# A change to a kernel

A Trainium2 kernel in Tile. Each change is traced through the code before it is run; then its result is given, and at the end why.

## The inputs

From the reference program:

~~~python
kernel_name = 'mk_cond_resid_d4_seqx_r4_21c2b9'
~~~

The reference program's inputs, by name, type and shape:

~~~text
x: float32 [8, 256, 512]
cond_2048: float32 [8, 512]
L0_cond_Wq: float32 [256, 256]
L0_cond_Wo: float32 [256, 256]
L1_cond_W_emb: float32 [512, 1024]
L1_cond_b_emb: float32 [1024]
L1_cond_g_norm: float32 [512]
L1_cond_W_qkv: float32 [512, 1536]
L1_cond_g_q: float32 [32]
L1_cond_g_k: float32 [32]
L1_cond_W_out: float32 [512, 512]
L2_cond_coupling: float32 [512, 512]
L2_cond_bias: float32 [512]
L3_cond_W_ih: float32 [512, 1536]
L3_cond_W_hh: float32 [512, 1536]
L3_cond_b_ih: float32 [1536]
L3_cond_b_hh: float32 [1536]
~~~

## The kernel

This version passes the check below.

~~~python
import math
from contextlib import ExitStack
import concourse.bass as bass
from concourse import mybir
from concourse.masks import make_identity
from concourse._compat import with_exitstack
F32 = mybir.dt.float32
AF = mybir.ActivationFunctionType
ALU = mybir.AluOpType
AX = mybir.AxisListType
PSUM = bass.MemoryType.PSUM
P = 128
B, T, D = 8, 256, 512
NJ = D // P
def attention(ctx, tc, cst, x, cond, wqT, woT, w_emb, b_emb, g_norm, w_qkv, g_q, g_k, w_out, follow):
    nc = tc.nc
    ident = cst["ident"]
    condT = cst["condT"]
    NEG = 1e30
    EPS = 1e-6
    DH = 32
    SC = 1.0 / math.sqrt(DH)
    U = 8
    wp = ctx.enter_context(tc.tile_pool(name="a_w", bufs=1))
    big = ctx.enter_context(tc.tile_pool(name="a_big", bufs=1))
    two = ctx.enter_context(tc.tile_pool(name="a_two", bufs=2))
    sm = ctx.enter_context(tc.tile_pool(name="a_sm", bufs=6))
    first = ExitStack()
    fone = first.enter_context(tc.tile_pool(name="a_fone", bufs=1, side="right"))
    ftwo = first.enter_context(tc.tile_pool(name="a_ftwo", bufs=2, side="right"))
    ps_s = ctx.enter_context(tc.tile_pool(name="a_ps_s", bufs=6, space=PSUM))
    ps_c = ctx.enter_context(tc.tile_pool(name="a_ps_c", bufs=1, space=PSUM))
    def bank(shape, name):
        return ps_s.tile(shape, F32, tag="s", name=name)
    def line(name):
        return sm.tile([P, D], F32, tag="line", name=name, bufs=6)
    dram = ctx.enter_context(tc.tile_pool(name="a_dram", bufs=1, space=bass.MemoryType.DRAM))
    x2d = {}
    xs, mks = {}, {}
    def load(b):
        xs[b] = two.tile([P, 2, D], F32, tag="x", name=f"x_{b}", bufs=4)
        nc.sync.dma_start(xs[b], x[b].rearrange("(k p) t -> p k t", p=P))
        mks[b] = fone.tile([P, D], F32, tag="mk", name=f"mk_{b}", bufs=2)
        nc.sync.dma_start(mks[b], cond[b].partition_broadcast(P))
    wq_sb = fone.tile([P, 2, 256], F32, name="wq_sb")
    with tc.manual_schedule():
        nc.sync.dma_start(wq_sb, wqT.rearrange("(k p) e -> p k e", p=P))
        load(0)
        cst["rest"]()
        vec = wp.tile([12, P], F32, name="vec")
        nc.sync.dma_start(vec[0:8, :], b_emb.rearrange("(f p) -> f p", p=P))
        nc.sync.dma_start(vec[8:12, :], g_norm.rearrange("(f p) -> f p", p=P))
        gq_sb = wp.tile([P, 1], F32, name="gq_sb")
        gk_sb = wp.tile([P, 1], F32, name="gk_sb")
        for i in range(4):
            nc.sync.dma_start(gq_sb[32 * i : 32 * i + 32, :], g_q.unsqueeze(1))
            nc.sync.dma_start(gk_sb[32 * i : 32 * i + 32, :], g_k.unsqueeze(1))
        wemb = [
            two.tile([P, 2 * D], F32, tag=tag, name=f"wemb_{k}", bufs=bufs)
            for k, (tag, bufs) in enumerate((("qT", 1), ("kT", 1), ("vt", 2), ("vt", 2)))
        ]
        for k in range(NJ):
            nc.sync.dma_start(wemb[k], w_emb[k * P : (k + 1) * P, :])
        load(1)
        wo_sb = fone.tile([P, 2, 256], F32, name="wo_sb")
        nc.sync.dma_start(wo_sb, woT.rearrange("(k p) e -> p k e", p=P))
        wqkv_sb = wp.tile([P, NJ, 3 * D], F32, name="wqkv_sb")
        nc.sync.dma_start(wqkv_sb, w_qkv.rearrange("(k p) f -> p k f", p=P))
        wout_sb = wp.tile([P, NJ, D], F32, name="wout_sb")
        nc.sync.dma_start(wout_sb, w_out.rearrange("(k p) f -> p k f", p=P))
    gqs = wp.tile([P, 1], F32, name="gqs")
    mhalf = wp.tile([P, 16], F32, name="mhalf")
    nc.vector.memset(mhalf, -0.5)
    ones = wp.tile([P, P], F32, name="ones")
    nc.vector.memset(ones, 1.0)
    negT = wp.tile([P, NJ, B], F32, name="negT")
    nc.vector.tensor_scalar(negT, condT, NEG, -NEG, ALU.mult, ALU.add)
    mxp0 = [fone.tile([P, NJ, P], F32, name=f"mxp0_{i}") for i in range(2)]
    mxp1 = wp.tile([P, 2, P], F32, name="mxp1")
    for t in (*mxp0, mxp1):
        nc.vector.memset(t, 0.0)
    G = wp.tile([P, NJ, B], F32, name="G")
    shift = wp.tile([P, NJ, B], F32, name="shift")
    vecT = wp.tile([P, 12], F32, name="vecT")
    ssT = wp.tile([P, 8, B], F32, name="ssT")
    def modulation():
        nc.vector.tensor_scalar_mul(gqs, gq_sb, SC)
        pv = bank([P, 28], "pvs")
        nc.tensor.transpose(pv, cst["vecs"], ident[0:28, 0:28])
        nc.vector.tensor_copy(cst["vecS"], pv)
        pv = bank([P, 12], "pv")
        nc.tensor.transpose(pv, vec, ident[0:12, 0:12])
        nc.vector.tensor_copy(vecT, pv)
        pe = bank([P, 8, B], "pe")
        for f in range(8):
            for k in range(NJ):
                nc.tensor.matmul(
                    pe[:, f, :],
                    lhsT=wemb[k][:, f * P : (f + 1) * P],
                    rhs=condT[:, k, :],
                    start=(k == 0),
                    stop=(k == NJ - 1),
                )
        nc.vector.tensor_tensor(ssT, pe, vecT[:, 0:8].unsqueeze(2).to_broadcast([P, 8, B]), ALU.add)
        nc.vector.tensor_scalar_add(G, ssT[:, 0:NJ, :], 1.0)
        nc.vector.tensor_tensor(G, G, vecT[:, 8:12].unsqueeze(2).to_broadcast([P, NJ, B]), ALU.mult)
        nc.vector.tensor_copy(shift, ssT[:, NJ:8, :])
        for c in range(NJ):
            nc.vector.tensor_add(wout_sb[:, c, c * P : (c + 1) * P], wout_sb[:, c, c * P : (c + 1) * P], ident)
    def values(pc, half, v, exs):
        for k in range(2 * len(exs)):
            for h in range(4):
                nc.tensor.matmul(
                    pc[32 * h : 32 * h + 32, half, :],
                    lhsT=v(k, h) if half == 0 else ones[:, 0:DH],
                    rhs=exs[k // 2][h][:, k % 2, :],
                    start=(k == 0),
                    stop=(k == 2 * len(exs) - 1),
                )
    def weigh(pc, out, n):
        r = sm.tile([P, 256], F32, tag="r", name=f"r_{n}", bufs=2)
        nc.vector.reciprocal(r, pc[:, 1, :])
        nc.vector.tensor_mul(out, pc[:, 0, :], r)
    qms, qtoks, means, scs, bcs, pc0s, ctxTs = {}, {}, {}, {}, {}, {}, {}
    def project(b, e):
        if e == 0:
            qms[b] = ftwo.tile([P, 2, D], F32, tag="qm", name=f"qm_{b}")
            qtoks[b] = ftwo.tile([P, NJ, 256], F32, tag="qtok", name=f"qtok_{b}")
        ps = bank([P, D], f"psq_{b}_{e}")
        for k in range(2):
            nc.tensor.matmul(
                ps, lhsT=wq_sb[:, k, e * P : (e + 1) * P], rhs=xs[b][:, k, :], start=(k == 0), stop=(k == 1)
            )
        nc.vector.tensor_mul(qms[b][:, e, :], ps, mks[b])
        qt = line(f"qt_{b}_{e}")
        means[b, e] = sm.tile([P, 1], F32, tag="mean", name=f"mean_{b}_{e}")
        nc.scalar.activation(qt, ps, AF.Identity, accum_out=means[b, e])
        nc.gpsimd.tensor_scalar_mul(means[b, e], means[b, e], -1.0 / D)
        return qt
    def project_out(b, e, qt):
        pt = bank([P, NJ, P], f"ptq_{b}_{e}")
        for c in range(NJ):
            nc.tensor.transpose(pt[:, c, :], qt[:, c * P : (c + 1) * P], ident)
        nc.scalar.copy(qtoks[b][:, :, e * P : (e + 1) * P], pt)
    def scores0(b, e, kc):
        qm = qms[b]
        ss = [bank([P, D], f"s0_{b}_{e}_{kc}_{h}") for h in range(4)]
        for h in range(4):
            r = 32 * h
            nc.tensor.matmul(
                ss[h], lhsT=qm[r : r + 32, e, kc * P : (kc + 1) * P], rhs=qm[r : r + 32, e, :], start=True, stop=True
            )
        sc = ftwo.tile([P, 4, D], F32, tag="sc", name=f"sc_{b}_{e}_{kc}", bufs=6)
        for h in range(4):
            nc.scalar.copy(sc[:, h, :], ss[h])
        scs[b, e, kc] = sc
    def maxima0(b, e, qc):
        nc.vector.tensor_reduce(
            mxp0[e].rearrange("p q (h i) -> p q h i", i=32)[:, qc, :, 0], scs[b, e, qc], AX.X, ALU.max
        )
    def rows0(b, e):
        pt = bank([P, NJ, P], f"pm0_{b}_{e}")
        for qc in range(NJ):
            nc.tensor.transpose(pt[:, qc, :], mxp0[e][:, qc, :], ident)
        mrow = ftwo.tile([P, D], F32, tag="mrow", name=f"mrow0_{b}_{e}", bufs=1)
        nc.scalar.copy(mrow, pt.rearrange("p q n -> p (q n)"))
        bc = bcs[b, e] = ftwo.tile([P, 4, D], F32, tag="bc", name=f"bc_{b}_{e}")
        row = dram.tile([4, D], F32, tag="row", name=f"row_{b}_{e}", bufs=2)
        nc.sync.dma_start(row, mrow.rearrange("(h i) n -> h i n", i=32)[:, 0, :])
        nc.sync.dma_start(bc, row.rearrange("h n -> (h n)").partition_broadcast(P).rearrange("p (h n) -> p h n", h=4))
    def weights0(b, e, kc):
        sc = scs[b, e, kc]
        nc.vector.tensor_sub(sc, sc, bcs[b, e])
        nc.scalar.activation(sc, sc, AF.Exp, bias=negT[:, kc, b : b + 1], scale=SC)
    def values0(b, e, kc):
        if kc == 0:
            if e == 0:
                ctxTs[b] = fone.tile([P, 2, D], F32, tag="ctxT", name=f"ctxT_{b}")
            pc0s[b, e] = [ps_c.tile([P, D], F32, tag=f"c{i}", name=f"pc0_{b}_{e}_{i}") for i in range(2)]
        sc = scs.pop((b, e, kc))
        for half in range(2):
            for h in range(4):
                o = e * P + h * DH
                nc.tensor.matmul(
                    pc0s[b, e][half][32 * h : 32 * h + 32, :],
                    lhsT=qtoks[b][:, kc, o : o + DH] if half == 0 else ones[:, 0:DH],
                    rhs=sc[:, h, :],
                    start=(kc == 0),
                    stop=(kc == NJ - 1),
                )
    def weigh0(b, e):
        fill = ftwo.tile([P, D], F32, tag="fill", name=f"fill_{b}_{e}", bufs=1)
        nc.gpsimd.tensor_scalar(fill, mks[b], -1.0, means[b, e], ALU.add, ALU.mult)
        cx = ctxTs[b][:, e, :]
        pv, pn = pc0s[b, e]
        for i in range(2):
            t = slice(256 * i, 256 * i + 256)
            r = sm.tile([P, 256], F32, tag="r", name=f"r_0_{b}_{e}_{i}", bufs=2)
            nc.vector.reciprocal(r, pn[:, t])
            nc.vector.scalar_tensor_tensor(cx[:, t], r, 1e30, pv[:, t], ALU.min, ALU.mult)
        nc.gpsimd.tensor_tensor(cx, cx, mks[b], ALU.mult)
        nc.gpsimd.tensor_tensor(cx, cx, fill, ALU.add)
    def masked_out(b):
        for m in range(2):
            ps = bank([P, D], f"pso_{b}_{m}")
            for k in range(2):
                nc.tensor.matmul(
                    ps, lhsT=wo_sb[:, k, m * P : (m + 1) * P], rhs=ctxTs[b][:, k, :], start=(k == 0), stop=(k == 1)
                )
            nc.vector.tensor_add(xs[b][:, m, :], ps, xs[b][:, m, :])
    xhs, xnTs, qTs, kTs, vts, mrows1, exs1, oTs = {}, {}, {}, {}, {}, {}, {}, {}
    def normalize(b):
        ss = sm.tile([P, 2], F32, tag="ss", name=f"ss_{b}")
        xh = [line(f"xh_{b}_{m}") for m in range(2)]
        for m in range(2):
            nc.scalar.activation(xh[m], xs[b][:, m, :], AF.Square, accum_out=ss[:, m : m + 1])
        rr = sm.tile([P, 2], F32, tag="rr", name=f"rr_{b}")
        nc.gpsimd.tensor_scalar(rr, ss, 1.0 / D, EPS, ALU.mult, ALU.add)
        nc.gpsimd.tensor_tensor(rr, rr, mhalf[:, 0:2], ALU.pow)
        for m in range(2):
            nc.scalar.activation(xh[m], xs[b][:, m, :], AF.Copy, scale=rr[:, m : m + 1])
        xhs[b] = xh
    def modulate(b):
        xnT = xnTs[b] = big.tile([P, NJ, 256], F32, tag="xnT", name=f"xnT_{b}")
        xh = xhs[b]
        for c2 in range(2):
            pt = bank([P, 2, 256], f"ptx_{b}_{c2}")
            for i in range(2):
                c = 2 * c2 + i
                for m in range(2):
                    nc.tensor.transpose(pt[:, i, m * P : (m + 1) * P], xh[m][:, c * P : (c + 1) * P], ident)
            for i in range(2):
                c = 2 * c2 + i
                nc.scalar.activation(
                    xnT[:, c, :], pt[:, i, :], AF.Identity, bias=shift[:, c, b : b + 1], scale=G[:, c, b : b + 1]
                )
    def qkv(b, part, m):
        n = f"{b}_{m}_{part}"
        ps = bank([P, D], f"psqkv_{n}")
        for c in range(NJ):
            nc.tensor.matmul(
                ps,
                lhsT=xnTs[b][:, c, m * P : (m + 1) * P],
                rhs=wqkv_sb[:, c, part * D : (part + 1) * D],
                start=(c == 0),
                stop=(c == NJ - 1),
            )
        if part == 2:
            if m == 0:
                vts[b] = two.tile([P, 2, D], F32, tag="vt", name=f"vt_{b}", bufs=2)
            nc.scalar.copy(vts[b][:, m, :], ps)
            return None
        sq = line(f"sq_{n}")
        nc.scalar.activation(sq, ps, AF.Square)
        qr = line(f"qr_{n}")
        nc.scalar.copy(qr, ps)
        return sq, qr
    def qkv_norm(b, part, m, sq, qr):
        n = f"{b}_{m}_{part}"
        s16 = sm.tile([P, 16], F32, tag="s16", name=f"s16_{n}")
        nc.vector.tensor_reduce(s16, sq.rearrange("p (h d) -> p h d", d=DH), AX.X, ALU.add)
        r16 = sm.tile([P, 16], F32, tag="r16", name=f"r16_{n}")
        nc.gpsimd.tensor_scalar(r16, s16, 1.0 / DH, EPS, ALU.mult, ALU.add)
        nc.gpsimd.tensor_tensor(r16, r16, mhalf[:, 0:16], ALU.pow)
        nc.gpsimd.tensor_tensor(
            qr.rearrange("p (h d) -> p h d", d=DH),
            qr.rearrange("p (h d) -> p h d", d=DH),
            r16.unsqueeze(2).to_broadcast([P, 16, DH]),
            ALU.mult,
        )
    def qkv_out(b, part, m, qr):
        pt = bank([P, NJ, P], f"ptqk_{b}_{m}_{part}")
        for c in range(NJ):
            nc.tensor.transpose(pt[:, c, :], qr[:, c * P : (c + 1) * P], ident)
        ts, tag, g = ((qTs, "qT", gqs), (kTs, "kT", gk_sb))[part]
        if m == 0:
            ts[b] = two.tile([P, NJ, 256], F32, tag=tag, name=f"{tag}_{b}", bufs=1)
        nc.scalar.activation(ts[b][:, :, m * P : (m + 1) * P], pt, AF.Copy, scale=g)
    def maxima1(b, c):
        qT, kT = qTs[b], kTs[b]
        ss = [bank([P, 2, 256], f"n1_{b}_{c}_{h}") for h in range(4)]
        for qc in range(2):
            for h in range(4):
                r = 32 * h
                nc.tensor.matmul(
                    ss[h][:, qc, :],
                    lhsT=qT[r : r + 32, c, qc * P : (qc + 1) * P],
                    rhs=kT[r : r + 32, c, :],
                    start=True,
                    stop=True,
                )
        for h in range(4):
            nc.vector.tensor_reduce(mxp1[:, :, 32 * h], ss[h], AX.X, ALU.max)
    def rows1(b, c):
        pt = bank([P, 2, P], f"pm1_{b}_{c}")
        for qc in range(2):
            nc.tensor.transpose(pt[:, qc, :], mxp1[:, qc, :], ident)
        mrows1[b, c] = two.tile([P, 256], F32, tag="mrow1", name=f"mrow1_{b}_{c}")
        nc.scalar.activation(mrows1[b, c], pt.rearrange("p q n -> p (q n)"), AF.Copy, scale=-1.0)
    def weights1(b, c):
        qT, kT, mrow = qTs[b], kTs[b], mrows1[b, c]
        ss = [bank([P, 2, 256], f"s1_{b}_{c}_{h}") for h in range(4)]
        for i in range(2):
            for h in range(4):
                r = 32 * h
                nc.tensor.matmul(
                    ss[h][:, i, :],
                    lhsT=kT[r : r + 32, c, i * P : (i + 1) * P],
                    rhs=qT[r : r + 32, c, :],
                    start=True,
                    stop=False,
                )
            for h in range(4):
                r = 32 * h
                nc.tensor.matmul(
                    ss[h][:, i, :], lhsT=ones[r : r + 1, :], rhs=mrow[r : r + 1, :], start=False, stop=True
                )
        exs1[b, c] = []
        for h in range(4):
            ex = sm.tile([P, 2, 256], F32, tag="ex1", name=f"ex1_{b}_{c}_{h}", bufs=4)
            nc.scalar.activation(ex, ss[h], AF.Exp)
            exs1[b, c].append(ex)
    def values1(b, c):
        if c == 0:
            oTs[b] = big.tile([P, NJ, 256], F32, tag="oT", name=f"oT_{b}")
        pc = bank([P, 2, 256], f"pc1_{b}_{c}")
        for half in range(2):
            values(pc, half, lambda k, h: vts[b][:, k, c * P + h * DH : c * P + (h + 1) * DH], [exs1[b, c]])
        weigh(pc, oTs[b][:, c, :], f"1_{b}_{c}")
    def modulated_out(b, m):
        n = f"{b}_{m}"
        ps = bank([P, D], f"psx2_{n}")
        for c in range(NJ):
            nc.tensor.matmul(
                ps, lhsT=oTs[b][:, c, m * P : (m + 1) * P], rhs=wout_sb[:, c, :], start=(c == 0), stop=(c == NJ - 1)
            )
        x2 = line(f"x2_{n}")
        nc.vector.tensor_tensor(
            x2.rearrange("p (m j i) -> p j m i", j=NJ, m=NJ),
            ps.rearrange("p (j m i) -> p j m i", j=NJ, m=NJ),
            xs[b][:, m, :].rearrange("p (j m i) -> p j m i", j=NJ, m=NJ),
            ALU.add,
        )
        return x2
    def modulated_turn(b, m, x2):
        pt = bank([P, NJ, P], f"ptx2_{b}_{m}")
        for j in range(NJ):
            nc.tensor.transpose(pt[:, j, :], x2[:, j * P : (j + 1) * P], ident)
        if "x2T" in cst:
            nc.scalar.copy(cst["x2T"][:, :, b, m * P : (m + 1) * P], pt)
            return
        o = line(f"x2o_{b}_{m}")
        nc.scalar.copy(o, pt.rearrange("p j n -> p (j n)"))
        x2d[b, m] = dram.tile([P, D], F32, name=f"x2d_{b}_{m}")
        nc.sync.dma_start(x2d[b, m], o)
    PARTS = ((2, 0), (2, 1), (1, 0), (1, 1), (0, 0), (0, 1))
    norms, parts, HEADS, OUT = [], {}, [], []
    for b in range(B):
        per = 2 if b >= B - 2 else 1
        norms.append(U * b + U + (2 if b == B - 1 else 3))
        start = norms[b] + (2 if b != B - 2 else 3)
        for i, part in enumerate(PARTS):
            parts.setdefault(start + i // per, []).append((b, *part))
        HEADS.append(start + len(PARTS) // per)
        OUT.append(HEADS[b] + 6)
    def at(g, rel, n=1):
        b, r = divmod(g - rel, U)
        return (b, r) if 0 <= b < B and r < n else None
    def heads(g, rel):
        for b in range(B):
            if 0 <= g - HEADS[b] - rel < NJ:
                return b, g - HEADS[b] - rel
        return None
    left = {}
    def leave(kind):
        for key in [k for k in left if k[0] == kind]:
            yield *key[1:], left.pop(key)
    with tc.manual_schedule():
        for g in range(-5, OUT[-1] + 3):
            for a in leave("qt"):
                project_out(*a)
            if g == OUT[-1] + 2:
                cst["soon"]()
            for a in leave("x2"):
                modulated_turn(*a)
            if g - 1 in norms:
                modulate(norms.index(g - 1))
            if a := at(g, 2, U):
                values0(a[0], a[1] // 4, a[1] % 4)
            if a := at(g, -4, U):
                scores0(a[0], a[1] // 4, a[1] % 4)
            if a := at(g, 1, U):
                weights0(a[0], a[1] // 4, a[1] % 4)
            for a in leave("qkv"):
                qkv_out(*a)
            if a := at(g, -5, 2):
                left["qt", a[0], a[1]] = project(*a)
            if a := at(g, U + 2):
                masked_out(a[0])
            if g == 4:
                modulation()
            if g in norms:
                normalize(norms.index(g))
            made = [(part, qkv(*part)) for part in parts.get(g, ())]
            for b in range(B):
                if g - OUT[b] in (0, 1):
                    left["x2", b, g - OUT[b]] = modulated_out(b, g - OUT[b])
            if a := heads(g, 1):
                rows1(*a)
            if a := heads(g, 0):
                maxima1(*a)
            if a := at(g, -4, U):
                maxima0(a[0], a[1] // 4, a[1] % 4)
            for part, lines in made:
                if lines:
                    qkv_norm(*part, *lines)
                    left["qkv", *part] = lines[1]
            if a2 := heads(g, 2):
                values1(*a2)
            if a2 := heads(g, 1):
                weights1(*a2)
            if (a2 := at(g, 2, U)) and a2[1] % 4 == 3:
                weigh0(a2[0], a2[1] // 4)
            if a and a[1] % 4 == 3:
                rows0(a[0], a[1] // 4)
            if (a2 := at(g, -7)) and a2[0] > 1:
                load(a2[0])
            if g == U * B + 2:
                first.close()
                follow()
                for (b, m), d in x2d.items():
                    nc.sync.dma_start(
                        cst["x2T"][:, :, b, m * P : (m + 1) * P], d.rearrange("p (j n) -> p j n", j=NJ)
                    )
def scan_weights(pool, nc, cT, w_ih, w_hh):
    tiles = []
    for name, w in (("cT", cT), ("wih", w_ih), ("whh", w_hh)):
        t = pool.tile([P, NJ, w.shape[1]], F32, name=f"{name}_sb")
        for j in range(NJ):
            nc.sync.dma_start(t[32 * j : 32 * j + 32], w.rearrange("(j m i) n -> j i m n", j=NJ, m=NJ)[j])
        tiles.append(t if w.shape[1] == D else t.rearrange("p m (g n) -> p m g n", n=D))
    return tiles
def scans(ctx, tc, cst, bias, b_ih, b_hh, x2T, out):
    nc = tc.nc
    condS = cst["condS"]
    DT, EPSL, ALPHA, BETA, CLAMP = 0.01, 0.08, 0.7, 0.8, 20.0
    A1, A2, A6 = 0.5 * DT, DT, DT / 6.0
    OFF = ALPHA / BETA
    aE = A1 * EPSL
    LM = aE * BETA
    IC = (A1, A1, A2, A6)
    LIN = (1.0 + A1, A1, A2, 1.0 / 3.0 + A6)
    CUB = tuple(c / 3.0 for c in IC)
    WP = (
        -A1,
        -A1 + A1 * LM,
        -A2 + A2 * LM * (1.0 - LM),
        -A6 + A6 * 2.0 * LM * (1.0 - LM + LM * LM),
    )
    EQ = (
        (),
        (1.0 - A1 * aE,),
        (1.0 + A2 * LM * aE, -A2 * aE),
        (
            -1.0 / 3.0 - A6 * 2.0 * LM * LM * aE,
            1.0 / 3.0 + A6 * 2.0 * LM * aE,
            2.0 / 3.0 - A6 * 2.0 * aE,
        ),
    )
    PP = 1.0 - A6 * EPSL * BETA * (
        1.0 + 2.0 * (1.0 - LM) + 2.0 * (1.0 - LM + LM * LM) + 1.0 - 2.0 * LM * (1.0 - LM + LM * LM)
    )
    PQ = (
        A6 * EPSL * (1.0 - BETA * (2.0 * aE - 2.0 * LM * aE + 2.0 * LM * LM * aE)),
        A6 * EPSL * (2.0 - BETA * (2.0 * aE - 2.0 * LM * aE)),
        A6 * EPSL * (2.0 - BETA * 2.0 * aE),
        A6 * EPSL,
    )
    wp = ctx.enter_context(tc.tile_pool(name="s_w", bufs=1))
    st = ctx.enter_context(tc.tile_pool(name="s_st", bufs=3))
    tmp = ctx.enter_context(tc.tile_pool(name="s_tmp", bufs=3))
    chp = ctx.enter_context(tc.tile_pool(name="s_ch", bufs=4))
    two = ctx.enter_context(tc.tile_pool(name="s_two", bufs=2))
    psp = ctx.enter_context(tc.tile_pool(name="s_ps", bufs=1, space=PSUM))
    def rows(j):
        return slice(32 * j, 32 * j + 32)
    cT_sb, wih_sb, whh_sb = cst["weights"]
    vecT = cst["vecS"]
    US = (A1, A1, A2, A6)
    stt = nc.vector.scalar_tensor_tensor
    TS = 4
    LAG = 2 * TS - 1
    US_CH = 16
    HM = NJ // 2
    us, x3T = {}, {}
    def tanh_half(src, half, n):
        tT = tmp.tile([P, HM, B], F32, tag=f"tT{half}", name=f"tT{half}_{n}")
        nc.scalar.activation(tT, src[:, half * HM : (half + 1) * HM, :], AF.Tanh)
        return tT
    q, tT = condS, cst["tanh"]
    ic_ps = [psp.tile([P, P], F32, name=f"ic{i}") for i in range(2)]
    for t in ic_ps:
        nc.vector.memset(t, 0.0)
    ubias = wp.tile([P, 4, NJ], F32, name="ubias")
    for s in range(4):
        nc.vector.tensor_scalar(ubias[:, s, :], vecT[:, 0:NJ], US[s], -US[s] * OFF, ALU.mult, ALU.add)
    p = st.tile([P, NJ, B], F32, tag="p", name="p_init")
    nc.vector.tensor_scalar_add(p, condS, -OFF)
    W = tmp.tile([P, 5, NJ, B], F32, tag="W", name="W_init")
    for s in range(4):
        stt(W[:, s], p, WP[s], ubias[:, s, :].unsqueeze(2).to_broadcast([P, NJ, B]), ALU.mult, ALU.add)
    nc.vector.tensor_scalar_mul(W[:, 4], p, PP)
    for s in range(4):
        stt(W[:, s], x2T[:, :, :, 0], US[s], W[:, s], ALU.mult, ALU.add)
    pg_ps = psp.tile([P, P], F32, name="pg")
    gi_ps = psp.tile([P, 3, P], F32, name="gi")
    idle_ps = psp.tile([P, P], F32, name="idle")
    hqs = psp.tile([P, 2, NJ, B], F32, name="hqs")
    sqmm = psp.tile([P, 2, 2, NJ, B], F32, name="sqmm")
    own = psp.tile([P, 8, NJ, B], F32, name="own")
    tr, nn1, tn, hm = (own[:, i] for i in range(4))
    pgt = own[:, 4:8].rearrange("p m a b -> p m (a b)")
    hzs = [wp.tile([P, NJ, 120], F32, name=f"hz{i}") for i in range(3)]
    gbias = wp.tile([P, 12, 32], F32, name="gbias")
    gis = [wp.tile([P, 16, 32], F32, name=f"gis{i}") for i in range(3)]
    def gru_init(part):
        if part < 3:
            nc.gpsimd.memset(hzs[part], 0.0)
        if part == 3:
            nc.gpsimd.tensor_copy(state3(hzs[0]), condS.unsqueeze(2).to_broadcast([P, NJ, 3, B]))
        if part in (4, 5, 6):
            nc.gpsimd.tensor_copy(
                gis[part - 4][:, 8:12, :], vecT[:, NJ + 20 : NJ + 24].unsqueeze(2).to_broadcast([P, 4, 32])
            )
        if part in (7, 8, 9):
            g = 4 * (part - 7)
            nc.gpsimd.tensor_copy(
                gbias[:, g : g + 4, :], vecT[:, NJ + g : NJ + g + 4].unsqueeze(2).to_broadcast([P, 4, 32])
            )
        if part in (7, 8):
            nc.gpsimd.tensor_tensor(
                gbias[:, g : g + 4, :],
                gbias[:, g : g + 4, :],
                vecT[:, NJ + 12 + g : NJ + 16 + g].unsqueeze(2).to_broadcast([P, 4, 32]),
                ALU.add,
            )
    def state3(hz):
        return hz.rearrange("p k (g x) -> p k g x", x=40)[:, :, :, 0:B]
    def drive(c, s, m):
        if (s, m) == (0, 0):
            us[c] = two.tile([P, US_CH, 4, NJ, B], F32, tag="us", name=f"us_{c}")
        nc.scalar.activation(
            us[c][:, :, s, m, :].rearrange("p t b -> p b t"),
            x2T[:, m, :, c * US_CH : (c + 1) * US_CH],
            AF.Identity,
            bias=ubias[:, s, m : m + 1],
            scale=US[s],
        )
    def scaled(x, coefs):
        c = tmp.tile([P, 4, NJ, B], F32, tag="cx", name="cx", bufs=4)[:, 0 : len(coefs)]
        for i, f in enumerate(coefs):
            nc.scalar.activation(c[:, i], x, AF.Copy, scale=f)
        return c
    def linear_p(t, pt):
        x = tmp.tile([P, 5, NJ, B], F32, tag="W", name=f"W_{t}")
        c = scaled(pt, WP)
        nc.gpsimd.tensor_tensor(x[:, 0:4], c, us[t // US_CH][:, t % US_CH], ALU.add)
        nc.scalar.activation(x[:, 4], pt, AF.Copy, scale=PP)
        return x
    def take(i, x):
        c = scaled(x, [EQ[s][i] for s in range(i + 1, 4)] + [PQ[i]])
        nc.gpsimd.tensor_tensor(W[:, i + 1 : 5], W[:, i + 1 : 5], c, ALU.add)
    def coupling(tT, ps):
        for k in range(NJ):
            for j in range(NJ):
                nc.tensor.matmul(
                    ps[32 * j : 32 * j + B, :],
                    lhsT=tT[k // HM][:, k % HM, :],
                    rhs=cT_sb[:, k, j * P : (j + 1) * P],
                    start=(k == 0),
                    stop=(k == NJ - 1),
                )
    INPUTS = (((0, 0, 3), (1, 0, 1)), ((1, 1, 3), (2, 0, 2)), ((2, 2, 3), (3, 0, 3)), ())
    def input_gates(c, part):
        for k, g0, g1 in INPUTS[part]:
            for j in range(NJ):
                nc.tensor.matmul(
                    gi_ps[rows(j), g0:g1, :],
                    lhsT=x3T[c][:, k, :],
                    rhs=wih_sb[:, k, g0:g1, j * P : (j + 1) * P],
                    start=(k == 0),
                    stop=(k == NJ - 1),
                )
    def input_gate_out(c, g):
        x = tmp.tile([P, NJ, 32], F32, tag="git", name=f"git_{c}_{g}", bufs=2)
        nc.vector.transpose(x.rearrange("p m n -> p (m n)"), gi_ps[:, g, :])
        d = 4 * g if g < 2 else 12
        nc.gpsimd.tensor_tensor(gis[c % 3][:, d : d + 4, :], x, gbias[:, 4 * g : 4 * g + 4, :], ALU.add)
    FILL = ((), ((0, 0, 2),), ((0, 2, 3), (1, 0, 3), (2, 0, 1)), ((2, 1, 3), (3, 0, 3)))
    def gru_products(tau, s):
        for k, g0, g1 in FILL[s]:
            for g in range(g0, g1):
                for j in range(NJ):
                    nc.tensor.matmul(
                        pg_ps[rows(j), :],
                        lhsT=hzs[tau % 3][:, k, 32 * g : 32 * g + 32],
                        rhs=whh_sb[:, k, g, j * P : (j + 1) * P],
                        start=((k, g) == (0, 0)),
                        stop=((k, g) == (NJ - 1, 2)),
                    )
    gru = {}
    def of_step(tau):
        return slice(B * (tau % TS), B * (tau % TS) + B)
    def gru_1(tau):
        nc.vector.transpose(pgt.rearrange("p m n -> p (m n)"), pg_ps)
        v = tmp.tile([P, 12, B], F32, tag="v", name=f"v_{tau}", bufs=2)
        nc.vector.tensor_add(
            v.rearrange("p (g m) b -> p g m b", m=NJ),
            pgt.rearrange("p m (g b) -> p g m b", b=B)[:, 0:3],
            gis[tau // TS % 3].rearrange("p (g m) n -> p g m n", m=NJ)[:, 0:3, :, of_step(tau)],
        )
        nc.scalar.activation(tr, v[:, 0:4, :], AF.Tanh, scale=0.5)
        tz = tmp.tile([P, NJ, B], F32, tag="tz", name=f"tz_{tau}", bufs=2)
        nc.scalar.activation(tz, v[:, 4:8, :], AF.Tanh, scale=0.5)
        z = tmp.tile([P, NJ, B], F32, tag="z", name=f"z_{tau}", bufs=2)
        nc.gpsimd.tensor_scalar(z, tz, 0.5, 0.5, ALU.mult, ALU.add)
        zh = tmp.tile([P, NJ, B], F32, tag="zh", name=f"zh_{tau}", bufs=2)
        nc.gpsimd.tensor_tensor(zh, z, hzs[tau % 3][:, :, 0:B], ALU.mult)
        z1 = tmp.tile([P, NJ, B], F32, tag="z1", name=f"z1_{tau}", bufs=2)
        nc.gpsimd.tensor_scalar(z1, tz, -0.5, 0.5, ALU.mult, ALU.add)
        gru.update(v=v, zh=zh, z1=z1)
    def gru_2(tau):
        stt(nn1, tr, 1.0, gru["v"][:, 8:12, :], ALU.add, ALU.mult)
        nn = tmp.tile([P, NJ, B], F32, tag="nn", name=f"nn_{tau}", bufs=2)
        stt(nn, nn1, 0.5, gis[tau // TS % 3][:, 12:16, of_step(tau)], ALU.mult, ALU.add)
        nc.scalar.activation(tn, nn, AF.Tanh)
    def gru_3():
        nc.vector.tensor_mul(hm, tn, gru["z1"])
    def gru_4(tau):
        hz = hzs[(tau + 1) % 3]
        nc.vector.tensor_tensor(
            state3(hz),
            hm.unsqueeze(2).to_broadcast([P, NJ, 3, B]),
            gru["zh"].unsqueeze(2).to_broadcast([P, NJ, 3, B]),
            ALU.add,
        )
        x = x3T[tau // TS][:, :, of_step(tau)]
        nc.gpsimd.tensor_tensor(x, x, hz[:, :, 0:B], ALU.add)
    def write_out(c):
        o = two.tile([P, NJ, 32], F32, tag="o", name=f"o_{c}")
        nc.vector.transpose(o.rearrange("p m n -> p (m n)"), x3T[c].rearrange("p m n -> p (m n)"))
        for j in range(NJ):
            nc.sync.dma_start(
                out[:, c * TS : (c + 1) * TS, j * P : (j + 1) * P].rearrange("b t n -> t b n"),
                o[rows(j)].rearrange("p m n -> p (m n)"),
            )
    def keep_warm(rounds):
        for k in range(rounds):
            for j in range(NJ):
                nc.tensor.matmul(
                    idle_ps[32 * j : 32 * j + B, :],
                    lhsT=condS[:, k, :],
                    rhs=cT_sb[:, k, j * P : (j + 1) * P],
                    start=True,
                    stop=True,
                )
    with tc.manual_schedule():
        made = []
        for t in range(T + LAG + 1):
            osc = t < T
            tau = t - LAG
            prod, cell = 0 <= tau < T, 1 <= tau <= T
            inp = TS <= t < T + TS
            c, part = t // TS - 1, t % TS
            if osc:
                if t % TS == 0:
                    x3T[t // TS] = chp.tile([P, NJ, 32], F32, tag="x3T", name=f"x3T_{t // TS}")
                qs = q
            for s in range(4):
                n = f"{t}_{s}"
                ic = ic_ps[s % 2]
                if osc:
                    coupling(tT, ic)
                if inp and s == 0:
                    input_gates(c, part)
                if t < T + LAG and (not prod or s == 0) and not (inp and s == 0 and INPUTS[part]):
                    keep_warm(2)
                if not osc and t < T + LAG and s == 3:
                    keep_warm(2)
                if osc:
                    sq, mm, hq = sqmm[:, 0, s % 2], sqmm[:, 1, s % 2], hqs[:, s % 2]
                    nc.scalar.activation(sq, qs, AF.Square, scale=math.sqrt(CUB[s]))
                if cell and s == 0:
                    gru_1(tau - 1)
                if cell and s == 1:
                    gru_2(tau - 1)
                if osc:
                    if s == 3:
                        stt(W[:, 4], qs, PQ[3], W[:, 4], ALU.mult, ALU.add)
                        p = st.tile([P, NJ, B], F32, tag="p", name=f"p_{t}")
                        nc.vector.tensor_scalar(p, W[:, 4], CLAMP - OFF, -CLAMP - OFF, ALU.min, ALU.max)
                    stt(mm, sq, LIN[s], qs, ALU.subtract, ALU.mult)
                if cell and s == 1:
                    gru_3()
                if osc:
                    nc.vector.tensor_sub(hq, W[:, s], mm)
                if cell and s == 1:
                    gru_4(tau - 1)
                if prod:
                    gru_products(tau, s)
                if osc:
                    if s < 3:
                        take(s, qs)
                    if s == 2 and t // US_CH + 1 < T // US_CH:
                        drive(t // US_CH + 1, t % US_CH // NJ, t % NJ)
                    if t == 0 and s < 3:
                        for i in range(*((0, 5), (5, 10), (10, 16))[s]):
                            drive(0, i // NJ, i % NJ)
                    if 0 < t < TS and s > 0:
                        gru_init(3 * t - 3 + s - 1)
                    if t == TS and s == 1:
                        gru_init(9)
                    if s == 3 and t + 1 < T:
                        W_next = linear_p(t + 1, p)
                if s == 3:
                    now, made = made, []
                    if cell and (tau - 1) % TS == TS - 1:
                        made.append((tau - 1) // TS)
                    if not osc:
                        now, made = now + made, []
                    for x in now:
                        write_out(x)
                if inp and (part, s) in ((2, 2), (2, 3), (3, 2)):
                    input_gate_out(c, {(2, 2): 0, (2, 3): 1, (3, 2): 2}[part, s])
                if osc:
                    qn = tmp.tile([P, NJ, B], F32, tag="qn", name=f"qn_{n}", bufs=4)
                    tTn = []
                    for half in range(2):
                        m2 = slice(half * HM, (half + 1) * HM)
                        icT = tmp.tile([P, HM, 32], F32, tag=f"icT{half}", name=f"icT{half}_{n}", bufs=2)
                        nc.vector.transpose(icT.rearrange("p m n -> p (m n)"), ic[:, half * 64 : half * 64 + 64])
                        stt(qn[:, m2, :], icT[:, :, 0:B], IC[s], hq[:, m2, :], ALU.mult, ALU.add)
                        if s < 3 or t + 1 < T:
                            tTn.append(tanh_half(qn, half, n))
                    tT = tTn
                    qs = qn
            if osc:
                q = st.tile([P, NJ, B], F32, tag="q", name=f"q_{t}")
                nc.gpsimd.tensor_scalar(q, qs, CLAMP, -CLAMP, ALU.min, ALU.max)
                if t + 1 < T:
                    W = W_next
                x = x3T[t // TS][:, :, of_step(t)]
                nc.gpsimd.tensor_tensor(x, x2T[:, :, :, t], q, ALU.add)
@with_exitstack
def tile_kernel(
    ctx: ExitStack, tc, x, cond, wqT, woT, w_emb, b_emb, g_norm, w_qkv, g_q, g_k, w_out, cT, bias, w_ih, w_hh, b_ih, b_hh, out
):
    nc = tc.nc
    cp = ctx.enter_context(tc.tile_pool(name="const", bufs=1))
    ident = cp.tile([P, P], F32, name="ident")
    make_identity(nc, ident)
    condT = cp.tile([P, NJ, B], F32, name="condT")
    condS = cp.tile([P, NJ, B], F32, name="condS")
    vecS = cp.tile([P, 28], F32, name="vecS")
    with tc.tile_pool(name="first", bufs=1) as fp, tc.tile_pool(name="first_ps", bufs=1, space=PSUM) as fps:
        cond_sb = fp.tile([B, D], F32, name="cond_sb")
        nc.sync.dma_start(cond_sb, cond)
        pc = fps.tile([P, NJ, B], F32, name="pc")
        for j in range(NJ):
            nc.tensor.transpose(pc[:, j, :], cond_sb[:, j * P : (j + 1) * P], ident[0:B, 0:B])
        nc.vector.tensor_copy(condT, pc)
        cond_p = fp.tile([B, D], F32, name="cond_p")
        nc.vector.tensor_copy(
            cond_p.rearrange("b (m j i) -> b j m i", j=NJ, m=NJ), cond_sb.rearrange("b (j m i) -> b j m i", j=NJ, m=NJ)
        )
        pc2 = fps.tile([P, NJ, B], F32, name="pc2")
        for m in range(NJ):
            nc.tensor.transpose(pc2[:, m, :], cond_p[:, m * P : (m + 1) * P], ident[0:B, 0:B])
        nc.vector.tensor_copy(condS, pc2)
    vec = cp.tile([28, P], F32, name="vecs")
    def rest():
        for r, v in ((0, bias), (4, b_ih), (16, b_hh)):
            for g in range(v.shape[0] // D):
                nc.sync.dma_start(
                    vec[r + 4 * g : r + 4 * g + 4, :].rearrange("m (j i) -> m j i", j=NJ),
                    v[g * D : (g + 1) * D].rearrange("(j m i) -> m j i", j=NJ, m=NJ),
                )
    tanh = cp.tile([P, 2, NJ // 2, B], F32, name="tanh0")
    def soon():
        nc.scalar.activation(tanh, condS.rearrange("p (s m) b -> p s m b", s=2), AF.Tanh)
        cst["tanh"] = [tanh[:, half] for half in range(2)]
    cst = {"soon": soon, "ident": ident, "condT": condT, "condS": condS, "vecS": vecS, "vecs": vec, "rest": rest}
    with ExitStack() as a:
        def follow():
            pool = ctx.enter_context(tc.tile_pool(name="s_weights", bufs=1, side="right", reuse_waits="tile"))
            cst["weights"] = scan_weights(pool, nc, cT, w_ih, w_hh)
            cst["x2T"] = pool.tile([P, NJ, B, T], F32, name="x2T")
        attention(a, tc, cst, x, cond, wqT, woT, w_emb, b_emb, g_norm, w_qkv, g_q, g_k, w_out, follow)
    with ExitStack() as s:
        scans(s, tc, cst, bias, b_ih, b_hh, cst["x2T"], out)
_INS = [
    ("x", False),
    ("cond_2048", False),
    ("L0_cond_Wq", True),
    ("L0_cond_Wo", True),
    ("L1_cond_W_emb", False),
    ("L1_cond_b_emb", False),
    ("L1_cond_g_norm", False),
    ("L1_cond_W_qkv", False),
    ("L1_cond_g_q", False),
    ("L1_cond_g_k", False),
    ("L1_cond_W_out", False),
    ("L2_cond_coupling", True),
    ("L2_cond_bias", False),
    ("L3_cond_W_ih", False),
    ("L3_cond_W_hh", False),
    ("L3_cond_b_ih", False),
    ("L3_cond_b_hh", False),
]
def kernel(**inputs):
    import numpy as np
    import concourse.bacc as bacc
    import concourse.tile as tile
    from concourse.bass_utils import run_bass_kernel_spmd
    nc = bacc.Bacc("TRN2", target_bir_lowering=False, num_devices=1)
    arrays, args = {}, []
    for name, transposed in _INS:
        a = np.asarray(inputs[name])
        a = np.ascontiguousarray(a.T if transposed else a)
        arrays[f"in_{name}"] = a
        args.append(nc.dram_tensor(f"in_{name}", a.shape, mybir.dt.from_np(a.dtype), kind="ExternalInput").ap())
    args.append(nc.dram_tensor("out_0", (B, T, D), F32, kind="ExternalOutput").ap())
    with tile.TileContext(nc) as tc:
        tile_kernel(tc, *args)
    r = run_bass_kernel_spmd(nc, [arrays], core_ids=[0])
    return r.results[0]["out_0"]
~~~

## The check

Each version is built for the chip and then run in the instruction-level simulator with its race detector on. The run must end, and the outputs must be finite and agree with the reference within bounds. A version can fail by a data race, a semaphore race, a deadlock, NaN or inf, wrong values, a read of memory that it has not written, or a refusal by the build. The simulator fills memory that was never written with NaN and refuses most reads of bytes that still belong to an earlier tile. Tile gives a tile its slot at its first write; tiles of one tag take their slots in the order in which the code first writes them, while other ready work may be reordered; a deadlock over slots is found when the kernel is built.

## Change 1, to the kernel above

~~~diff
--- before.py
+++ after.py
@@ -354,7 +354,7 @@
         x2d[b, m] = dram.tile([P, D], F32, name=f"x2d_{b}_{m}")
         nc.sync.dma_start(x2d[b, m], o)
     PARTS = ((2, 0), (2, 1), (1, 0), (1, 1), (0, 0), (0, 1))
-    norms, parts, HEADS, OUT = [], {}, [], []
+    norms, parts, HEADS, OUT, BEHIND = [], {}, [], [], []
     for b in range(B):
         per = 2 if b >= B - 2 else 1
         norms.append(U * b + U + (2 if b == B - 1 else 3))
@@ -363,6 +363,7 @@
             parts.setdefault(start + i // per, []).append((b, *part))
         HEADS.append(start + len(PARTS) // per)
         OUT.append(HEADS[b] + 6)
+        BEHIND.append(2 if per == 1 else 1)
     def at(g, rel, n=1):
         b, r = divmod(g - rel, U)
         return (b, r) if 0 <= b < B and r < n else None
@@ -391,6 +392,8 @@
                 scores0(a[0], a[1] // 4, a[1] % 4)
             if a := at(g, 1, U):
                 weights0(a[0], a[1] // 4, a[1] % 4)
+            if (a := at(g, 2, U)) and a[1] % 4 == 3:
+                weigh0(a[0], a[1] // 4)
             for a in leave("qkv"):
                 qkv_out(*a)
             if a := at(g, -5, 2):
@@ -403,25 +406,28 @@
                 normalize(norms.index(g))
             made = [(part, qkv(*part)) for part in parts.get(g, ())]
             for b in range(B):
-                if g - OUT[b] in (0, 1):
-                    left["x2", b, g - OUT[b]] = modulated_out(b, g - OUT[b])
-            if a := heads(g, 1):
-                rows1(*a)
-            if a := heads(g, 0):
-                maxima1(*a)
-            if a := at(g, -4, U):
-                maxima0(a[0], a[1] // 4, a[1] % 4)
+                if g - OUT[b] in (0, BEHIND[b]):
+                    m = int(g > OUT[b])
+                    left["x2", b, m] = modulated_out(b, m)
             for part, lines in made:
                 if lines:
                     qkv_norm(*part, *lines)
                     left["qkv", *part] = lines[1]
+            if a := heads(g, 1):
+                rows1(*a)
+            a, a1 = at(g, -4, U), heads(g, 0)
+            last = a and a[1] % 4 == 3
+            if last:
+                maxima0(a[0], a[1] // 4, 3)
+            if a1:
+                maxima1(*a1)
             if a2 := heads(g, 2):
                 values1(*a2)
             if a2 := heads(g, 1):
                 weights1(*a2)
-            if (a2 := at(g, 2, U)) and a2[1] % 4 == 3:
-                weigh0(a2[0], a2[1] // 4)
-            if a and a[1] % 4 == 3:
+            if a and not last:
+                maxima0(a[0], a[1] // 4, a[1] % 4)
+            if last:
                 rows0(a[0], a[1] // 4)
             if (a2 := at(g, -7)) and a2[0] > 1:
                 load(a2[0])
~~~

### Trace

**Step 1. The hunks, in order.**
- `BEHIND` is a new list, filled with `2 if per == 1 else 1`. It touches indices only.
- `weigh0` moves from late in the trip to directly after `weights0`. It touches `fill`, `r`, `ctxT`, and PSUM tags `c0`/`c1`.
- `modulated_out(b, 1)` moves from `OUT[b] + 1` to `OUT[b] + BEHIND[b]`. It touches tags `x`, `oT`, `line`, `s`.
- `qkv_norm` moves above `rows1`. It touches `s16`, `r16` and `line`.
- `maxima0` goes ahead of `maxima1` when `kc == 3`, otherwise after `weights1`. It touches `sc`, `mxp0`.
- `rows0` is now guarded by `last`.

**Step 2. The turn numbers.** With `U = 8`, `norms[b] = U * b + U + 3` gives 11, 19, 27, 35, 43, 51, 59 for b = 0 to 6, and 66 for b = 7. `start` is 13, 21, 29, 37, 45, 53, then 62 and 68. `len(PARTS) // per` is 6 for b ≤ 5 and 3 for b = 6, 7. So `HEADS` is 19, 27, 35, 43, 51, 59, 65, 71, and `OUT` is 25, 33, 41, 49, 57, 65, 71, 77. `BEHIND` is 2 for b = 0 to 5 and 1 for the last two. The second output half is therefore made at 27, 35, 43, 51, 59, 67, 72, 78; before the change it was 26, 34, 42, 50, 58, 66, 72, 78.

**Step 3. `weigh0` earlier.** Does it read the sums before they are complete? `values0(a[0], a[1] // 4, a[1] % 4)` stands above it in the same trip with the same `at(g, 2, U)`, and at `a[1] % 4 == 3` it issues the `stop=(kc == NJ - 1)` matmuls. Tile tracks that read after write. `masked_out` for the batch runs at 8b + 10, and the last `weigh0` at 8b + 9. `mks[b]` and `means[b, e]` were written at 8b − 4 or before. The order holds.

**Step 4. `maxima0`, `rows0` and the name `a`.** `a, a1 = at(g, -4, U), heads(g, 0)` binds `a`; up to `rows0` only `a2` is rebound, so `rows0(a[0], a[1] // 4)` uses the right tuple. For `kc` 0 to 2, `maxima0` runs after `weights1`, but in the trip that wrote `scs[b, e, kc]` through `scores0`. Its overwriter, `weights0`, comes five trips later. For `kc = 3` the fourth column set of `mxp0[e]` is written before `rows0` transposes it. `rows1(*a)` remains above `maxima1`, so `mxp1` is still transposed before being overwritten. Nothing is lost here.

**Step 5. `qkv_norm` earlier.** It reads `sq` and `qr` from `made`, filled above it. `mhalf` is set at the start. The `line` slots it holds are given back by `qkv_out` in the next trip, as the code order states. No new operand appears.

**Step 6. `oT`, one buffer.** Can `values1(b+1, 0)` overwrite `oT_b` before the later second half reads it? For b = 0 the writer runs at `HEADS[1] + 2` = 29, the reader at 27. For b = 5 both fall on 67 (`HEADS[6] + 2` = 67): `modulated_out(5, 1)` is above `values1` in the trip, and the vector write of `oT_6` waits on matmuls earlier in the PE stream. That is satisfiable.

**Step 7. `x2T` and `follow`.** At g = 66, `follow()` creates `x2T`. `x2_5_0`, made at 65, is turned at the head of 66 into `x2d`; `x2_5_1`, made at 67, is turned at 68 straight into `x2T`. The `x2d` loop runs over the entries made so far, so each half arrives once. The last half, made at 78, is turned at 79, the final trip.

**Step 8. `x`, four buffers.** `xs[b] = two.tile([P, 2, D], F32, tag="x", name=f"x_{b}", bufs=4)`. `x_4` takes the slot of `x_0` (`x_1` to `x_3` are still needed), so its load waits for every access to `x_0`. The last one is now which? `modulated_out(0, 1)` reads `xs[b][:, m, :]`, at g = 27.

The load: `at(g, -7)` is `divmod(g + 7, 8)`, which gives (4, 0) at g = 25. So `load(4)` is issued at the end of trip 25 and its `nc.sync.dma_start(xs[b], ...)` waits for that read.

The consumer: `at(g, -5, 2)` is `divmod(g + 5, 8)`, which gives (4, 0) at g = 27. So `project(4, 0)`, with `rhs=xs[b][:, k, :]` on `x_4`, falls in the same trip 27.

**Step 9. Which comes first in trip 27?** `left["qt", a[0], a[1]] = project(*a)` stands well above the loop that calls `modulated_out(b, m)`. Both issue matmuls on the PE, inside `with tc.manual_schedule():`, whose name and hand-written turn table indicate that the PE keeps code order. The Trainium skill states that on TensorE matmuls start and complete in program order; only weight loads are pulled ahead.

The cycle is then:
- PE: the matmul of `project(4, 0)` waits for the DMA of `x_4`.
- The DMA of `x_4` waits for the release of `x_0`.
- That release waits for the vector add in `modulated_out(0, 1)`.
- The add waits for its `ps` matmuls, which stand behind `project(4, 0)` on the PE.

Before the change the add was at 26, one trip ahead of `project`, and there was no cycle.

**Step 10. Is there an escape?** Could another `x` slot be free at 27? `x_1` is read until 35, `x_2` until 43, `x_3` until 51, so four tiles hold four slots. The same collision recurs for b = 1, 2, 3 at 35, 43, 51. For b = 4 and 5 there is no batch b + 4, so the change is harmless there. The one escape is that the builder moves `modulated_out` ahead of `project`. The body of `manual_schedule` is not printed; its use for an explicit turn table speaks against that.

**Step 11. Weighing.** The moved names, the PSUM sums, `oT` and `x2T` all hold. The fault met first is the slot cycle over tag `x` at g = 27: the load of `x_4` needs a release that lies behind the consumer of `x_4` on the same PE stream. No wrong value can come before it, since nothing proceeds. The forecast is a deadlock over slots, found when the kernel is built. Reordering by the builder is the remaining doubt.

Verdict before the run: it deadlocks (chance of passing: 10 in 100).

### Result

The version deadlocked.

~~~text
DeadlockException: Deadlock detected!
Tile x_4_1694 (needed by I-1695, InstDMACopy from kernel.py::42) is waiting for a slot of tag 'x' of pool 'a_two' (bufs=4); all of that tag's slots are held by x_0_122, x_1_154, x_2_628, x_3_1005.
If the tiles on a line above must be live at the same time, raise bufs= for their tag or give some of them another tag.
  line 839, in kernel: with tile.TileContext(nc) as tc:
~~~

## Trying a fix

Step 9 found this fault. `x_4_1694` is the tile that `load(4)` fills through I-1695, and `x_0_122` is the holder that its cycle keeps; `x_1_154`, `x_2_628` and `x_3_1005` fill the other slots of the bufs=4, as step 10 counted.

~~~diff
--- before.py
+++ after.py
@@ -397,4 +397,8 @@
             for a in leave("qkv"):
                 qkv_out(*a)
+            for b in range(B):
+                if g - OUT[b] in (0, BEHIND[b]):
+                    m = int(g > OUT[b])
+                    left["x2", b, m] = modulated_out(b, m)
             if a := at(g, -5, 2):
                 left["qt", a[0], a[1]] = project(*a)
@@ -406,8 +410,4 @@
                 normalize(norms.index(g))
             made = [(part, qkv(*part)) for part in parts.get(g, ())]
-            for b in range(B):
-                if g - OUT[b] in (0, BEHIND[b]):
-                    m = int(g > OUT[b])
-                    left["x2", b, m] = modulated_out(b, m)
             for part, lines in made:
                 if lines:
~~~

At 27, 35, 43 and 51 the add that frees the old `x` now precedes `project`, so the cycle opens and `BEHIND` stays. The load still heads the sync queue for two trips; only an `x2d` store waits behind it, holding one `line` slot. Trip 27 needs four more of the six, and older lines are released above. No tile is added. A second fault hidden by the first is the remaining risk. Chance of passing: 87 in 100.

The patched version passed the check.

The run confirms that the moved loop cures the fault for the check: the version builds and its outputs agree; it was not run on a chip. `BEHIND` stays, but the output matmuls no longer follow `project` and the `qkv` products in their trip. "only an `x2d` store waits behind it" is false: the `mks_4` load stands behind that of `x_4` too. A fifth `x` buffer, if SBUF has room, is another place, untested.

## Why change 1 failed

When all slots of its tag are held, a tile waits until an earlier holder's last use is done, and neither that use nor any work that it waits for may itself wait, through data or through an engine's order, for the new tile. Here the last use is a vector add, and the matmuls that it waits for stand behind `project(4, 0)` on the PE. The slot wait is in the message; the trip numbers and the order within a trip come from the code. Before the change, the last read of the old `x` tile came one trip ahead of `project`, although its call stood lower in the trip.

On a chip. The build stops while the instructions are being ordered, so no program exists and nothing reaches a chip.

The trace in hindsight. The forecast of the trace was right, and for the reported cause. Steps 8 and 9 decided it.

Step 5 is false in part: "The `line` slots it holds are given back by `qkv_out` in the next trip". `qkv_out` receives only `lines[1]`, the `qr` tile; the `sq` tile has its last read in the `tensor_reduce` of `qkv_norm` in the same trip.

Step 9 took the PE order partly from the name `manual_schedule`, whose body is not printed, and step 10 left open that the builder might move `modulated_out` ahead. The deadlock settles that doubt, and the patched version, which makes that very move in the code, passes.

To carry over. When a change delays the last read of a tile in a hand-ordered turn table, compare the new trip of that read and of the work it waits for, and their places within the trip, with the first use of the tile that needs the same slot, here batch b + 4 under `bufs=4`.
